# A change to a kernel

A Trainium2 kernel in raw Bass. Each change is traced through the code before it is run; then its result is given, and at the end why.

## The inputs

From the reference program:

~~~python
kernel_name = 'mk_xattn_seq_d2_seqx_r8_78e5ef'
~~~

The reference program's inputs, by name, type and shape:

~~~text
x: float32 [8, 256, 256]
ctx_2048: float32 [8, 1601, 256]
mask_Bx1xSxS2_ff0: float32 [8, 1, 256, 1601]
L0_xattn_Wq: float32 [256, 256]
L0_xattn_bq: float32 [256]
L0_xattn_Wk: float32 [256, 64]
L0_xattn_bk: float32 [64]
L0_xattn_Wv: float32 [256, 64]
L0_xattn_bv: float32 [64]
L0_xattn_Wo: float32 [256, 256]
L0_xattn_bo: float32 [256]
L0_xattn_gamma: float32 [256]
L0_xattn_beta: float32 [256]
L1_xattn_ln1_w: float32 [256]
L1_xattn_ln1_b: float32 [256]
L1_xattn_ln2_w: float32 [256]
L1_xattn_ln2_b: float32 [256]
L1_xattn_maa_x: float32 [256]
L1_xattn_maa_w1: float32 [256, 160]
L1_xattn_maa_w2: float32 [5, 32, 256]
L1_xattn_maa_stack: float32 [1, 5, 256]
L1_xattn_time_decay: float32 [256]
L1_xattn_td_w1: float32 [256, 64]
L1_xattn_td_w2: float32 [64, 256]
L1_xattn_u: float32 [32, 8, 1]
L1_xattn_Wr: float32 [256, 256]
L1_xattn_Wk: float32 [256, 256]
L1_xattn_Wv: float32 [256, 256]
L1_xattn_Wg: float32 [256, 256]
L1_xattn_Wo: float32 [256, 256]
L1_xattn_gn_w: float32 [256]
L1_xattn_gn_b: float32 [256]
L1_xattn_ffn_maa_k: float32 [256]
L1_xattn_ffn_maa_r: float32 [256]
L1_xattn_Wfk: float32 [256, 256]
L1_xattn_Wfr: float32 [256, 256]
L1_xattn_Wfv: float32 [256, 256]
~~~

## The kernel

This version passes the check below. Parts that the changes do not touch are left out, as marked.

~~~python
from contextlib import ExitStack
from math import prod
import concourse.bass as bass
from concourse import mybir
F32, BF16, I32 = mybir.dt.float32, mybir.dt.bfloat16, mybir.dt.int32
ACT, ALU, AX = mybir.ActivationFunctionType, mybir.AluOpType, mybir.AxisListType
P = 128
B, L, S, E = 8, 256, 1601, 256
NH, KV, HD = 32, 8, 8
G = NH // KV
EC, LC = E // P, L // P
NC = -(-S // P)
WIDTH = [min(P, S - P * c) for c in range(NC)]
NK = 4
PIECE = [(0, 401), (401, 400), (801, 400), (1201, 400)]
SCALE = float(HD) ** -0.5
# ... lines 17 to 19 left out
SHIFT_ROW = len(Q_PARTS) * HD
ROWS = 96
RANGE, HEADROOM = 110.0, 45.0
GQ = 2
TILES = GQ * NC * 4
STEPS = GQ * NC
UNITS = G * LC * NK
TB = 2
T = TB * L
TC = T // P
# ... lines 30 to 36 stand in the diff
    def __init__(self, ctx, nc, name, per=1):
        self.sem, self.per = ctx.enter_context(nc.semaphore(name)), per
    def at(self, turn, k=None):
        return turn * self.per + (self.per if k is None else k)
    def before(self, turn, k=None):
        return turn * self.per + ((self.per if k is None else k) - self.per)
class Carver:
    def __init__(self, arena, start=0):
        self.arena, self.pos = arena, start
    def take(self, *shape, dt=F32, parts=P):
        n = prod(shape)
        words = n if dt == F32 else -(-n // 2)
        ap = self.arena[0:parts, self.pos:self.pos + words]
        self.pos += words
        assert self.pos <= self.arena.shape[1], (self.pos, self.arena.shape)
        if dt != F32:
            ap = ap.bitcast(dt)[:, 0:n]
        if len(shape) > 1:
            names = "abcd"[:len(shape)]
            ap = ap.rearrange(f"p ({' '.join(names)}) -> p {' '.join(names)}", **dict(zip(names, shape)))
        return ap
def build(nc, dram, out):
    ctx = ExitStack()
    with ctx:
        def sb(name, shape, dt=F32):
            return ctx.enter_context(nc.sbuf_tensor(name, shape, dt))
        def sig(name, per=1):
            return Signal(ctx, nc, name, per)
        k_parts_d = nc.dram_tensor("k_parts", [B, 3, KV * HD, S], BF16).ap()
        q_parts_d = nc.dram_tensor("q_parts", [B, 3, E, L], BF16).ap()
        shift_d = nc.dram_tensor("shift_parts", [B, 3, NH, L], BF16).ap()
        ident = sb("ident", [P, P])
        pick = sb("pick", [P, HD, P])
        gather = sb("gather", [P, HD, P])
        heads = sb("heads", [P, 32])
        block = sb("block", [P, P])
        ones = sb("ones", [P, P])
        w_kv = sb("w_kv", [P, EC, P])
        w_q = sb("w_q", [P, EC, E])
        w_o = sb("w_o", [P, EC, E])
        b_kv = sb("b_kv", [P, 1])
        chan = sb("chan", [P, len(CHANNEL_VECTORS), EC])
        rows = sb("rows", [P, 3, E])
        w1 = sb("w1", [P, EC, 160])
        w2 = sb("w2", [P, 4, E])
        w2_last = sb("w2_last", [32, E])
        td1 = sb("td1", [P, EC, 64])
        td2 = sb("td2", [64, E])
        wsq = {n: sb("w_" + n, [P, EC, E]) for n in SQUARE_WEIGHTS}
        first_rows = sb("first_rows", [P, EC, B, 2])
        s_init = sb("s_init", [P, EC, B, HD])
# ... lines 88 to 106 stand in the diff
        kv32 = in_a.take(S)
        k_parts = in_a.take(3, S, dt=BF16, parts=64)
        k_rest = in_a.take(S, parts=64)
        kv_sq = in_a.take(S)
        q32 = in_a.take(EC, L)
# ... lines 112 to 120 stand in the diff
        v_aug = [in_b.take(NC, 4, HD + 1) for _ in range(GQ)]
        r_den = in_b.take(G * LC, 4)
        attn = in_b.take(LC, E)
        attn_t = in_b.take(EC, L)
        x_rows = in_b.take(LC, E)
        y0 = in_b.take(LC, E)
        row_max = in_b.take(LC, NH)
        gap = in_b.take(LC, NH)
        reach = in_b.take(LC, NH)
        reach_sq = in_b.take(LC, NH)
        over = in_b.take(2)
        neg_shift = in_b.take(LC * NH)
        shift32 = in_b.take(P, parts=64)
        shift_rest = in_b.take(P, parts=64)
        shift_parts = in_b.take(3, P, dt=BF16, parts=64)
        partial_max = in_b.take(G, LC, NK)
        zeros = in_b.take(512)
        psum = ctx.enter_context(nc.psum_tensor("psum", [P, 8, 512], F32))
# ... lines 139 to 141 left out
        kv_proj, q_proj = sig("kv_proj", NK), sig("q_proj", EC)
        kv_biased, q_scaled = sig("kv_biased", NK), sig("q_scaled", EC)
        k_high, k_r1, k_mid, k_low = sig("k_high"), sig("k_r1"), sig("k_mid"), sig("k_low")
        q_high, q_r1, q_mid, q_low = sig("q_high"), sig("q_r1"), sig("q_mid"), sig("q_low")
        kv_squared, q_squared = sig("kv_squared"), sig("q_squared")
# ... lines 147 to 156 stand in the diff
        full_in = sig("full_in", 208)
        full_scored, full_reduced = sig("full_scored", KV * UNITS), sig("full_reduced", KV * UNITS)
        full_joined = sig("full_joined", KV)
        shift_neg, shift_turned, shift_kept = sig("shift_neg"), sig("shift_turned"), sig("shift_kept")
        shift_step, shift_split, shift_out = sig("shift_step", 3), sig("shift_split"), sig("shift_out", 32)
        b_in = [sig(f"b_in{g}", 208) for g in range(GQ)]
        b_mask_in, b_x_in = sig("b_mask_in", 16), sig("b_x_in", 16)
        v_copied = [sig(f"v_copied{g}", 2) for g in range(GQ)]
        scored = sig("scored", TILES)
        weighted = [sig(f"weighted{g}", NC) for g in range(GQ)]
# ... lines 167 to 169 left out
        o_kept, o_turned, o_normed = sig("o_kept", GQ), sig("o_turned", GQ), sig("o_normed", GQ)
        den_inverted = sig("den_inverted", GQ)
        attn_turned, attn_kept, wo_done = sig("attn_turned"), sig("attn_kept"), sig("wo_done")
        bo_added, x0_ready = sig("bo_added"), sig("x0_ready")
        def const_loads():
# ... lines 175 to 185 left out
            for n, name in enumerate(["L0_xattn_bo", "L0_xattn_gamma", "L0_xattn_beta"]):
                yield rows[:, n, :], c[name].rearrange("(a n) -> a n", a=1).broadcast_to([P, E])
# ... lines 188 to 202 left out
        pa_kv = [psum[:, n, :] for n in range(NK)]
        pa_q = psum[:, 4, :].rearrange("p (c l) -> p c l", c=EC)
# ... lines 205 to 212 stand in the diff
        p_shift = psum[0:64, 7, 0:128]
        ps = [psum[:, 2 * s:2 * s + 2, :].rearrange("p a n -> p (a n)") for s in range(2)]
        po = psum[:, 4:6, :]
        pt = psum[:, 6:8, :].rearrange("p a (b n) -> p (a b) n", n=P)
        p_wo = psum[:, 7, :].rearrange("p (c n) -> p c n", c=LC)
        in_c = Carver(arena)
        xn = in_c.take(TC, E)
        xa = in_c.take(EC, TB, L + 1)
        sx = in_c.take(EC, TB, L)
        mix = in_c.take(EC, TB, L)
        h_a = in_c.take(T)
        h_b = in_c.take(T, parts=32)
        tmp = [in_c.take(EC, TB, L) for _ in range(2)]
        xm = [in_c.take(EC, TB, L) for _ in range(5)]
        k_c, v_c, r_c, g_c = (in_c.take(EC, TB, L) for _ in range(4))
        w_c = in_c.take(EC, TB, L + 1)
        td_h = in_c.take(T, parts=64)
        a_c = [in_c.take(EC, TB, L + 1) for _ in range(2)]
        s_c = [in_c.take(EC, TB, L + 1) for _ in range(2)]
        y_c = [in_c.take(EC, TB, L) for _ in range(2)]
# ... lines 233 to 249 stand in the diff
        xxx_done, xxx_used, xm_ready = sig("xxx_done", 5), sig("xxx_used", 5), sig("xm_ready", 5)
        td1_done, td1_ready, td2_done, w_log_ready, w_ready = (
# ... lines 252 to 256 left out
        v_spread, v_spread_used = sig("v_spread", HD), sig("v_spread_used", HD)
        s_ready, y_ready, y_used = sig("s_ready", HD), sig("y_ready", HD), sig("y_used", HD)
# ... lines 259 to 266 left out
        def pair(n):
            return psum[:, 2 * n:2 * n + 2, :].rearrange("p e (b l) -> p e b l", b=TB)
        def pair_rows(n):
            return psum[:, 2 * n:2 * n + 2, :].rearrange("p a (t n) -> p (a t) n", n=E)
# ... lines 271 to 285 stand in the diff
              .then_inc(landed.sem, 16)
        @block_ctx.sync
        def _(sp):
            sp.wait_ge(zeroed.sem, 2)
            for dst, src in consts:
                sp.dma_start(dst, src).then_inc(const_in.sem, 16)
            with sp.Fori(0, B) as b:
                sp.wait_ge(q_proj.sem, q_proj.at(b, 0))
                sp.dma_start(ctx_t, dram["ctx_t"][bass.ds(b, 1)].rearrange("a (c p) s -> p (a c) s", p=P))\
                  .then_inc(a_in.sem, 16)
                sp.dma_start(x_t, dram["x_t"][bass.ds(b, 1)].rearrange("a (c p) l -> p (a c) l", p=P))\
# ... lines 297 to 299 left out
            sp.wait_ge(stacks_cleared.sem, 1)
            for g in range(GQ):
# ... lines 302 to 325 stand in the diff
            with sp.Fori(0, B) as b:
                load_group(b, 0)
                general = sp.value_load(flags[0:1, bass.ds(b, 1)], min_val=0, max_val=1)
# ... lines 329 to 335 left out
                sp.dma_start(x_rows, dram["x"][bass.ds(b, 1)].rearrange("a (c p) n -> p (a c) n", p=P))\
                  .then_inc(b_x_in.sem, 16)
            with sp.Fori(0, NPAIR) as i:
                sp.wait_ge(out_ready.sem, out_ready.at(i))
                sp.dma_start(out[bass.ds(i, 1)].rearrange("a t p n -> p (a t) n"), y_out).then_inc(out_stored.sem, 16)
            sp.wait_ge(out_stored.sem, out_stored.at(NPAIR - 1))
        @block_ctx.gpsimd
        def _(pool):
# ... lines 344 to 349 stand in the diff
                pool.dma_start(k_parts_d[bass.ds(b, 1)].rearrange("a t d s -> d (a t) s"), k_parts)\
                    .then_inc(parts_out.sem, 16)
                pool.wait_ge(q_low.sem, q_low.at(b))
                for c in range(EC):
                    dst = q_parts_d[bass.ds(b, 1), :, P * c:P * c + P, :]
                    pool.dma_start(dst.rearrange("a t p l -> p (a t) l"), q_parts[:, :, c, :]).then_inc(parts_out.sem, 16)
            with pool.Fori(0, B) as b:
                pool.wait_ge(shift_split.sem, shift_split.at(b))
                for c in range(LC):
                    dst = shift_d[bass.ds(b, 1), :, :, P * c:P * c + P]
                    pool.dma_start(dst.rearrange("a t h l -> h (a t) l"), shift_parts[NH * c:NH * c + NH, :, :])\
                        .then_inc(shift_out.sem, 16)
            pool.wait_ge(parts_out.sem, parts_out.at(B - 1))
# ... lines 363 to 369 stand in the diff
                    src = v_all[:, bass.ds(b, 1), :, 32 * g:32 * g + 32]
                    nc.gpsimd.tensor_copy(
                        v_aug[g][:, 0:NC - 1, :, 0:HD],
                        src[:, :, 0:NC - 1, :].rearrange("p a c (j d) -> p (a c) j d", d=HD)).then_inc(v_copied[g].sem, 1)
                    nc.gpsimd.tensor_copy(
# ... lines 375 to 380 stand in the diff
                    nc.gpsimd.tensor_tensor(xm[f], tmp[n % 2], xa[:, :, :, 1:L + 1], ALU.add).then_inc(xm_ready.sem, 1)
                for j in range(HD):
                    if j == 1:
                        pool.wait_ge(out_stored.sem, out_stored.at(i, 0))
                    if j >= 2:
# ... lines 386 to 391 stand in the diff
            act.wait_ge(zeroed.sem, 2)
            with act.Fori(0, B) as b:
# ... lines 394 to 396 left out
                for n, (at, w) in enumerate(PIECE):
                    act.wait_ge(kv_proj.sem, kv_proj.at(b, n + 1))
                    nc.scalar.activation(kv32[:, at:at + w], pa_kv[n][:, 0:w], ACT.Identity, bias=b_kv[:, 0:1])\
# ... lines 400 to 411 left out
            def exp_tiles(b, first):
                for n in range(TILES):
                    step, j = n // 4, n % 4
                    c = step % NC
                    if j == 0 and step < 2 and not first:
                        act.wait_ge(weighted[GQ - 1].sem, weighted[GQ - 1].before(b, NC - 1 + step))
# ... lines 418 to 422 left out
                    nc.scalar.activation(probs[step % 2][j][0:w, :], ps[n % 2][0:w, :], ACT.Exp).then_inc(exped.sem, 1)
# ... lines 424 to 433 stand in the diff
                    nc.scalar.activation(xa[:, e, :, 1:L + 1], pair(0)[:, e], ACT.Identity, bias=vec("ln1_b", e),
                                         scale=vec("ln1_w", e)).then_inc(xa_ready.sem, 1)
                act.wait_ge(h_done.sem, h_done.at(i))
                nc.scalar.activation(h_a, psum[:, 2, :], ACT.Tanh).then_inc(h_ready.sem, 1)
                nc.scalar.activation(h_b, psum[0:32, 3, :], ACT.Tanh).then_inc(h_ready.sem, 1)
                act.wait_ge(td1_done.sem, td1_done.at(i))
                nc.scalar.activation(td_h, psum[0:64, 6, :], ACT.Tanh).then_inc(td1_ready.sem, 1)
                act.wait_ge(k_done.sem, k_done.at(i))
                nc.scalar.activation(k_c, pair(0), ACT.Copy).then_inc(k_ready.sem, 1)
                act.wait_ge(vc_done.sem, vc_done.at(i))
                nc.scalar.activation(v_c, pair(1), ACT.Copy).then_inc(vc_ready.sem, 1)
                act.wait_ge(r_done.sem, r_done.at(i))
                nc.scalar.activation(r_c, pair(2), ACT.Copy).then_inc(r_ready.sem, 1)
                act.wait_ge(xm_ready.sem, xm_ready.at(i))
                act.wait_ge(td2_done.sem, td2_done.at(i))
                for e in range(EC):
                    last = nc.scalar.activation(w_log[:, e], pair(3)[:, e], ACT.Exp, bias=vec("time_decay", e))
                last.then_inc(w_log_ready.sem, 1)
                act.wait_ge(w_log_ready.sem, w_log_ready.at(i))
                nc.scalar.activation(w_c[:, :, :, 1:L + 1], w_log, ACT.Exp, scale=-1.0).then_inc(w_ready.sem, 1)
                act.wait_ge(g_done.sem, g_done.at(i))
                nc.scalar.activation(g_tanh, pair(0), ACT.Tanh, scale=0.5).then_inc(gt_ready.sem, 1)
# ... lines 456 to 464 stand in the diff
                                         scale=vec("ln2_w", e)).then_inc(xc_ready.sem, 1)
                act.wait_ge(kk_done.sem, kk_done.at(i))
                nc.scalar.activation(kk_relu, pair(2), ACT.Relu).then_inc(kk_relued.sem, 1)
# ... lines 468 to 472 left out
        def _(pe):
            def mm(dst, lhsT, rhs, start=True, stop=True):
                return nc.tensor.matmul(dst, lhsT, rhs, start=start, stop=stop)
            pe.wait_ge(const_in.sem, ALL_CONST)
            pe.wait_ge(zeroed.sem, 2)
            with pe.Fori(0, B) as b:
                pe.wait_ge(a_in.sem, a_in.at(b))
                pe.wait_ge(kv_biased.sem, kv_biased.at(b, 0))
                for n, (at, w) in enumerate(PIECE):
                    for e in range(EC):
                        last = mm(pa_kv[n][:, 0:w], w_kv[:, e, :], ctx_t[:, e, at:at + w], e == 0, e == EC - 1)
                    last.then_inc(kv_proj.sem, 1)
                pe.wait_ge(q_scaled.sem, q_scaled.at(b, 0))
                for m in range(EC):
                    for e in range(EC):
                        last = mm(pa_q[:, m, :], w_q[:, e, P * m:P * m + P], x_t[:, e, :], e == 0, e == EC - 1)
# ... lines 489 to 491 left out
                for c, w in enumerate(WIDTH):
# ... lines 493 to 499 stand in the diff
                        mm(pa_qn[:, at:at + 16], q_sq[:, m, P * lc:P * lc + P], heads[:, 0:16])
                pe.wait_ge(kv_squared.sem, kv_squared.at(b))
# ... lines 502 to 521 stand in the diff
                pe.wait_ge(flagged.sem, flagged.at(b))
                general = pe.value_load(flags[0:1, bass.ds(b, 1)], min_val=0, max_val=1)
                with pe.If(general > 0):
                    for g in range(GQ):
                        with pe.Fori(0, 4) as t:
                            pe.wait_ge(full_in.sem, full_in.at(b))
                            for u in range(UNITS):
                                hd, lc, n = u // (LC * NK), u // NK % LC, u % NK
                                at, w = PIECE[n]
                                base = b * full_reduced.per + g * 4 * UNITS + t * UNITS
# ... lines 532 to 538 stand in the diff
                with pe.Else():
                    pe.sem_inc(full_scored.sem, full_scored.per)
# ... lines 541 to 546 stand in the diff
            last.then_inc(acc_cleared.sem, 1)
            def score_tile(b, n, with_mask):
                g, step, j = n // (TILES // GQ), n // 4, n % 4
                c, slot = step % NC, ps[n % 2]
                w = WIDTH[c]
                if n % (TILES // GQ) == 0:
                    pe.wait_ge(b_in[g].sem, b_in[g].at(b))
                pe.wait_ge(exped.sem, exped.at(b, max(n - 1, 0)))
                for half in range(2):
                    last = mm(slot[0:w, 512 * half:512 * half + 512], k_stack[g][:, j, P * c:P * c + w],
                              q_stack[g][:, 4 * j + 2 * half:4 * j + 2 * half + 2, :], True, not with_mask)
                if with_mask:
                    for at in range(0, G * L, P):
                        lc = at // P % LC
                        last = mm(slot[0:w, at:at + P], mask_sb[:, lc, P * c:P * c + w], ident[:, :], False, True)
# ... lines 562 to 584 left out
            def turn_attention(n):
                pe.wait_ge(o_normed.sem, GQ * n)
# ... lines 587 to 649 left out
            def per_chunk(n, weight, x, done, start=True, stop=True):
                for e in range(EC):
                    last = mm(flat(pair(n))[:, e, :], weight, flat(x)[:, e, :], start, stop)
                last.then_inc(done.sem, 1)
            with pe.Fori(0, NPAIR) as i:
# ... lines 655 to 675 left out
                for e in range(EC):
                    last = mm(psum[0:64, 6, :], td1[:, e, :], flat(xm[1])[:, e, :], e == 0, e == EC - 1)
# ... lines 678 to 680 left out
                product(0, wsq["Wk"], xm[0], k_done)
                pe.wait_ge(td1_ready.sem, td1_ready.at(i))
                for m in range(EC):
                    last = mm(flat(pair(3))[:, m, :], td2[:, P * m:P * m + P], td_h)
# ... lines 685 to 687 left out
                product(1, wsq["Wv"], xm[2], vc_done)
                pe.wait_ge(xxx_used.sem, xxx_used.at(i, 5))
                pe.wait_ge(xm_ready.sem, xm_ready.at(i, 4))
                product(2, wsq["Wr"], xm[3], r_done)
                pe.wait_ge(k_ready.sem, k_ready.at(i))
                pe.wait_ge(xm_ready.sem, xm_ready.at(i, 5))
                product(0, wsq["Wg"], xm[4], g_done)
# ... lines 695 to 701 stand in the diff
                        pe.wait_ge(g_ready.sem, g_ready.at(i))
                    elif j == 2:
                        pe.wait_ge(bonus_ready.sem, bonus_ready.at(i))
                    elif j < HD:
# ... lines 706 to 716 stand in the diff
                per_chunk(1, block[:, :], d_sq, o_var)
                pe.wait_ge(og_ready.sem, og_ready.at(i))
                product_rows(0, og, wsq["Wo"], x1_done)
# ... lines 720 to 728 left out
        def _(dve):
            for g in range(GQ):
                nc.vector.memset(k_stack[g][0:3, :, :], 1.0)
# ... lines 732 to 737 stand in the diff
                dve.wait_ge(q_squared.sem, q_squared.at(b, 0))
                dve.wait_ge(q_proj.sem, q_proj.at(b))
                for m in range(EC):
                    nc.vector.tensor_scalar(q32[:, m, :], pa_q[:, m, :], vec("bq", m), SCALE, ALU.add, ALU.mult)\
# ... lines 742 to 747 left out
                nc.vector.tensor_copy(v_all[:, bass.ds(b, 1), 0:NC - 1, :].rearrange("p a c d -> p (a c) d"),
                                      pa_v[:, 0:NC - 1, :]).then_inc(v_kept.sem, 1)
                w = WIDTH[-1]
                nc.vector.tensor_copy(v_all[0:w, bass.ds(b, 1), NC - 1, :], pa_v[0:w, NC - 1:NC, :])\
                  .then_inc(v_kept.sem, 1)
                dve.wait_ge(k_mid.sem, k_mid.at(b))
                nc.vector.tensor_tensor(k_parts[:, 2, :], k_rest, k_parts[:, 1, :], ALU.subtract).then_inc(k_low.sem, 1)
                dve.wait_ge(q_mid.sem, q_mid.at(b))
# ... lines 756 to 782 stand in the diff
                for n in range(KV):
                    dve.wait_ge(sub_scored.sem, sub_scored.at(b, n + 1))
                    nc.vector.tensor_reduce(row_max.rearrange("p c h -> p h c")[:, G * n:G * n + G, :],
                                            pm[n % 2].rearrange("p (h c) k -> p h c k", c=LC), AX.X, ALU.max)\
                      .then_inc(sub_reduced.sem, 1)
                dve.wait_ge(sub_reduced.sem, sub_reduced.at(b))
                nc.vector.tensor_scalar(reach, row_max, RANGE, 0.0, ALU.add, ALU.max).then_inc(a2_step.sem, 1)
                dve.wait_ge(a2_step.sem, a2_step.at(b, 1))
                nc.vector.tensor_tensor(reach_sq, reach, reach, ALU.mult).then_inc(a2_step.sem, 1)
                dve.wait_ge(a2_step.sem, a2_step.at(b, 2))
                nc.vector.tensor_tensor(gap, upper[:, bass.ds(b, 1), :, :].rearrange("p a c h -> p (a c) h"), reach_sq,
                                        ALU.subtract).then_inc(a2_step.sem, 1)
                dve.wait_ge(a2_step.sem, a2_step.at(b, 3))
                nc.vector.tensor_reduce(over[:, 0:1], gap, AX.XY, ALU.max).then_inc(a2_step.sem, 1)
# ... lines 797 to 799 left out
                nc.vector.scalar_tensor_tensor(over[:, 1:2], mask_max[:, bass.ds(b, 1)], 0.0, over[:, 0:1], ALU.is_gt,
                                               ALU.add).then_inc(over_counted.sem, 1)
                dve.wait_ge(over_summed.sem, over_summed.at(b))
                nc.vector.tensor_scalar(flags[0:1, bass.ds(b, 1)], p_over, 1.0, None, ALU.min).then_inc(flagged.sem, 1)
# ... lines 804 to 806 left out
                with dve.If(general > 0):
                    for g in range(GQ):
                        with dve.Fori(0, 4) as t:
                            base = b * full_scored.per + g * 4 * UNITS + t * UNITS
                            for u in range(UNITS):
                                hd, lc, n = u // (LC * NK), u // NK % LC, u % NK
                                dve.wait_ge(full_scored.sem, base + (u + 1))
                                nc.vector.tensor_reduce(partial_max[:, hd, lc, n:n + 1], psum[:, u % 4, 0:PIECE[n][1]],
                                                        AX.X, ALU.max).then_inc(full_reduced.sem, 1)
# ... lines 816 to 825 left out
                nc.vector.tensor_scalar(neg_shift, row_max.rearrange("p c h -> p (c h)"), HEADROOM, -1.0, ALU.add,
                                        ALU.mult).then_inc(shift_neg.sem, 1)
# ... lines 828 to 843 left out
            def norm_output(n, g):
                dve.wait_ge(o_turned.sem, n + 1)
                t = pt.rearrange("p u (j d) -> p u j d", d=32)
                nc.vector.reciprocal(r_den, t[:, :, :, HD]).then_inc(den_inverted.sem, 1)
# ... lines 848 to 871 left out
            with dve.Fori(1, B) as b:
                finish_element(b)
                keep_output(b + 1, 0)
                norm_output(b * GQ, 0)
            finish_element(B)
            n_between = [0]
            def after(ins):
                n_between[0] += 1
                ins.then_inc(between.sem, 1)
                dve.wait_ge(between.sem, n_between[0])
            def all_moments():
                for t in range(B * LC):
                    last = nc.vector.bn_stats(stats_all[:, t, :], x0_all[:, t, :])
                after(last)
                for t in range(B * LC):
                    last = nc.vector.bn_aggr(moments_all[:, t, :], stats_all[:, t, :])
# ... lines 888 to 895 stand in the diff
            after(last)
            gamma, beta = (rows[:, n:n + 1, :].broadcast_to([P, B * LC, E]) for n in (1, 2))
# ... lines 898 to 905 stand in the diff
                def link(ins):
                    n_step[0] += 1
                    ins.then_inc(c_step.sem, 1)
                    dve.wait_ge(c_step.sem, c_step.at(i, n_step[0]))
                def token_before(which):
                    return nc.vector.tensor_copy(xa[:, :, :, 0], first_rows[:, :, bass.ds(i * TB, TB), which])
                def differences():
                    link(nc.vector.tensor_tensor(sx.rearrange("p e b l -> p (e b) l"),
                                                 xa[:, :, :, 0:L].rearrange("p e b l -> p (e b) l"),
                                                 xa[:, :, :, 1:L + 1].rearrange("p e b l -> p (e b) l"), ALU.subtract))
                def shift_mix(dst, name, done):
                    for e in range(EC):
                        last = nc.vector.scalar_tensor_tensor(dst[:, e], sx[:, e], vec(name, e), xa[:, e, :, 1:L + 1],
                                                              ALU.mult, ALU.add)
                    last.then_inc(done.sem, 1)
                for t in range(TC):
                    row = bass.ds(i * TC + t, 1)
# ... lines 923 to 950 left out
                for j in range(HD):
                    if j >= 2:
                        dve.wait_ge(s_ready.sem, s_ready.at(i, j - 1))
                    nc.vector.tensor_copy(a_c[j % 2][:, :, :, 0], s_init[:, :, bass.ds(i * TB, TB), j])
                    dve.wait_ge(v_spread.sem, v_spread.at(i, j + 1))
                    nc.vector.tensor_tensor(a_c[j % 2][:, :, :, 1:L + 1], k_c, pair((j + 2) % 3), ALU.mult)\
                      .then_inc(v_spread_used.sem, 1)
                    dve.wait_ge(v_spread_used.sem, v_spread_used.at(i, j + 1))
                    if j >= 2:
                        dve.wait_ge(y_ready.sem, y_ready.at(i, j - 1))
                    nc.vector.tensor_tensor_scan(s_c[j % 2].rearrange("p e b l -> p (e b l)"),
                                                 w_c.rearrange("p e b l -> p (e b l)"),
                                                 a_c[j % 2].rearrange("p e b l -> p (e b l)"), 0.0, ALU.mult, ALU.add)\
                      .then_inc(s_ready.sem, 1)
                dve.wait_ge(y_used.sem, y_used.at(i))
                nc.vector.tensor_tensor(o_c, pair(3), bonus, ALU.add).then_inc(o_ready.sem, 1)
                dve.wait_ge(o_ready.sem, o_ready.at(i))
# ... lines 968 to 976 stand in the diff
                nc.vector.scalar_tensor_tensor(flat(og), flat(d_c), 0.5, flat(g_c), ALU.mult, ALU.mult)\
                  .then_inc(og_ready.sem, 1)
                dve.wait_ge(x1_done.sem, x1_done.at(i))
                link(nc.vector.tensor_tensor(x1, pair_rows(0), x0_all[:, bass.ds(i * TC, TC), :], ALU.add))
                for t in range(TC):
                    last = nc.vector.bn_stats(stats_c[:, t, :], x1[:, t, :])
                link(last)
                nc.vector.memset(idle[:, :], 0.0)
# ... lines 985 to 992 stand in the diff
                last.then_inc(xn2_ready.sem, 1)
                link(token_before(0))
# ... lines 995 to 1000 left out
                link(nc.vector.scalar_tensor_tensor(ff, rr_tanh, 1.0, pair_rows(0), ALU.add, ALU.mult))
                nc.vector.scalar_tensor_tensor(y_out, ff, 0.5, x1, ALU.mult, ALU.add).then_inc(out_ready.sem, 1)
                assert n_step[0] == C_STEPS, n_step
# ... lines 1004 to 1048 left out
~~~

## The check

Each version is built for the chip and then run in the instruction-level simulator with its race detector on. The run must end, and the outputs must be finite and agree with the reference within bounds. A version can fail by a data race, a semaphore race, a deadlock, NaN or inf, wrong values, a read of memory that it has not written, or a refusal by the build. The simulator fills memory that was never written with NaN and refuses most reads of bytes that still belong to an earlier tile.

## Change 1, to the kernel above

~~~diff
--- before.py
+++ after.py
@@ -30,7 +30,7 @@
 NPAIR = B // TB
 CHANNEL_VECTORS = ["bq", "ln1_w", "ln1_b", "ln2_w", "ln2_b", "maa_x", "s0", "s1", "s2", "s3", "s4",
                    "time_decay", "u", "gn_w", "gn_b", "ffn_maa_k", "ffn_maa_r"]
-C_STEPS = 11
+C_STEPS = 9
 MIX_ORDER = [1, 0, 2, 3, 4]
 SQUARE_WEIGHTS = ["Wr", "Wk", "Wv", "Wg", "Wo", "Wfk", "Wfr", "Wfv"]
 class Signal:
@@ -88,19 +88,24 @@
         v_all = sb("v_all", [P, B, NC, KV * HD])
         mask_sb = sb("mask_sb", [P, LC, S])
         x0_all = sb("x0_all", [P, B * LC, E])
+        k_tops = sb("k_tops", [P, B])
         upper = sb("upper", [P, B, LC, NH])
         mask_max = sb("mask_max", [P, B])
         flags = sb("flags", [1, B], I32)
-        eps = sb("eps", [P, 2])
         stats_all = sb("stats_all", [P, B * LC, 6])
         moments_all = sb("moments_all", [P, B * LC, 2])
-        std_all = sb("std_all", [P, B * LC])
         rstd_all = sb("rstd_all", [P, B * LC])
+        eps = sb("eps", [P, 2])
+        minus_half = sb("minus_half", [P, T])
         idle = sb("idle", [1, 1])
         arena = sb("arena", [P, 27000])
         stacks = Carver(arena)
         k_stack = [stacks.take(4, S, dt=BF16, parts=ROWS) for _ in range(GQ)]
         q_stack = [stacks.take(4 * G, L, dt=BF16, parts=ROWS) for _ in range(GQ)]
+        at_end = Carver(arena, arena.shape[1] - 2 * GQ * 256)
+        k_sub = [[at_end.take(4, P, dt=BF16, parts=ROWS) for _ in range(GQ)] for _ in range(2)]
+        in_x0 = Carver(x0_all[:, :, :].rearrange("p r n -> p (r n)"))
+        q_sub = [q_stack, [in_x0.take(4 * G, L, dt=BF16, parts=ROWS) for _ in range(GQ)]]
         in_a = Carver(arena, stacks.pos)
         ctx_t = in_a.take(EC, S)
         x_t = in_a.take(EC, L)
@@ -112,9 +117,10 @@
         q_parts = in_a.take(3, EC, L, dt=BF16)
         q_rest = in_a.take(EC, L)
         q_sq = in_a.take(EC, L)
-        k_max = in_a.take(4)
-        k_max_row = in_a.take(32)
-        k_max_all = in_a.take(KV)
+        k_extra = in_a.take(1)
+        k_row = in_a.take(32)
+        k_diagonal = in_a.take(B, KV)
+        k_max_all = in_a.take(B, KV)
         in_b = Carver(arena, stacks.pos)
         probs = [[in_b.take(G * L) for _ in range(4)] for _ in range(2)]
         o_raw = [in_b.take(G * L) for _ in range(GQ)]
@@ -147,10 +153,11 @@
         v_turned, v_kept = sig("v_turned"), sig("v_kept", 2)
         normed, k_reduced, k_turned = sig("normed"), sig("k_reduced"), sig("k_turned")
         k_first = sig("k_first", 2)
+        norms_kept = sig("norms_kept")
         k_joined, k_spread, k_spread_in = sig("k_joined"), sig("k_spread"), sig("k_spread_in")
         bound_in, mask_seen = sig("bound_in"), sig("mask_seen")
         parts_out = sig("parts_out", 48)
-        sub_in = [sig(f"sub_in{g}", 192) for g in range(GQ)]
+        sub_in = [[sig(f"sub_in{turn}{g}", 192) for g in range(GQ)] for turn in range(2)]
         sub_scored, sub_reduced = sig("sub_scored", KV), sig("sub_reduced", KV)
         a2_step = sig("a2_step", 5)
         over_counted, over_summed, flagged = sig("over_counted"), sig("over_summed"), sig("flagged")
@@ -205,8 +212,8 @@
         pa_v = psum[:, 5:7, :].rearrange("p a (c d) -> p (a c) d", d=KV * HD)
         pa_qn = psum[:, 7, 448:512]
         pa_kn = psum[:, 7, 0:401]
-        pa_kt = psum[0:1, 7, 0:128]
-        pa_ks = psum[:, 7, 128:160]
+        pa_kt = psum[0:B, 7, 0:128]
+        pa_ks = psum[:, 6, 0:B * KV]
         pm = [psum[:, 2 * s:2 * s + 2, :].rearrange("p a (b k) -> p (a b) k", k=P) for s in range(2)]
         pf = [psum[:, 2 * s:2 * s + 2, :] for s in range(2)]
         p_over = psum[0:1, 6, 0:1]
@@ -233,17 +240,18 @@
         stats_c = in_c.take(TC, 6)
         moments_c = in_c.take(TC, 2)
         rstd_c = in_c.take(TC)
-        std_c = in_c.take(TC)
         def as_rows(buf):
             return buf.rearrange("p e b l -> p (e b l)").rearrange("p (t n) -> p t n", n=E)
         g_tanh, w_log = mix, tmp[0]
         rk, bonus = tmp[0], tmp[1]
-        o_c, d_c, d_sq, rs_c, og = xm
+        o_c, d_c, d_sq, rstd_o, og = xm
         xk2, xr2, kk_relu, kk_c = k_c, r_c, v_c, xm[0]
         x1, y_out = as_rows(y_c[0]), as_rows(y_c[1])
         rr_tanh, ff = as_rows(xm[1]), as_rows(xm[2])
-        between, var_ready, std_ready = sig("between"), sig("var_ready"), sig("std_ready")
-        var2_ready, std2_ready, rs_ready = sig("var2_ready"), sig("std2_ready"), sig("rs_ready")
+        between, var_ready, rstd_ready = sig("between"), sig("var_ready"), sig("rstd_ready")
+        var2_ready, rstd2_ready = sig("var2_ready"), sig("rstd2_ready")
+        eps_added, eps2_added = sig("eps_added"), sig("eps2_added")
+        var_o_ready, rstd_o_ready = sig("var_o_ready"), sig("rstd_o_ready")
         c_step = sig("c_step", C_STEPS)
         xn_ready, xt_turned, xa_ready = sig("xn_ready"), sig("xt_turned"), sig("xa_ready", EC)
         mix_ready, h_done, h_ready = sig("mix_ready"), sig("h_done"), sig("h_ready", 2)
@@ -271,15 +279,15 @@
         def flat(ap):
             return ap.rearrange("p e b l -> p e (b l)")
         block_ctx = ctx.enter_context(nc.Block())
-        def load_keys(sp, b, g, n_keys, landed):
+        def load_keys(sp, b, g, n_keys, dst, landed):
             for r, part in enumerate(K_PARTS):
                 src = k_parts_d[bass.ds(b, 1), part, 32 * g:32 * g + 32, 0:n_keys]
-                sp.dma_start(k_stack[g][HD * r:HD * r + HD, :, 0:n_keys],
+                sp.dma_start(dst[g][HD * r:HD * r + HD, :, 0:n_keys],
                              src.rearrange("a (t d) s -> d (a t) s", d=HD)).then_inc(landed.sem, 16)
-        def load_queries(sp, b, g, landed):
+        def load_queries(sp, b, g, dst, landed):
             for r, part in enumerate(Q_PARTS):
                 src = q_parts_d[bass.ds(b, 1), part, P * g:P * g + P, :]
-                sp.dma_start(q_stack[g][HD * r:HD * r + HD, :, :],
+                sp.dma_start(dst[g][HD * r:HD * r + HD, :, :],
                              src.rearrange("a (h d) l -> d (a h) l", d=HD)).then_inc(landed.sem, 16)
         def load_mask(sp, b, landed):
             sp.dma_start(mask_sb[:, :, :], dram["mask"][bass.ds(b, 1)].rearrange("a (c p) s -> p (a c) s", p=P))\
@@ -302,24 +310,36 @@
                 sp.dma_start(k_stack[g][SHIFT_ROW:SHIFT_ROW + 3, :, :], k_stack[g][0:3, :, :]).then_inc(ones_in.sem, 16)
             sp.wait_ge(ones_in.sem, 32)
             sp.wait_ge(parts_out.sem, parts_out.at(B - 1))
-            with sp.Fori(0, B) as b:
-                sp.wait_ge(shift_neg.sem, shift_neg.at(b, 0))
+            sp.wait_ge(norms_kept.sem, B)
+            def load_first(b, turn):
                 for g in range(GQ):
-                    load_keys(sp, b, g, P, sub_in[g])
-                    load_queries(sp, b, g, sub_in[g])
+                    load_keys(sp, b, g, P, k_sub[turn], sub_in[turn][g])
+                    load_queries(sp, b, g, q_sub[turn], sub_in[turn][g])
+            def load_full(b):
                 sp.wait_ge(flagged.sem, flagged.at(b))
                 general = sp.value_load(flags[0:1, bass.ds(b, 1)], min_val=0, max_val=1)
                 with sp.If(general > 0):
                     for g in range(GQ):
-                        load_keys(sp, b, g, S, full_in)
+                        load_keys(sp, b, g, S, k_stack, full_in)
                     load_mask(sp, b, full_in)
                 with sp.Else():
                     sp.sem_inc(full_in.sem, full_in.per)
+            load_first(0, 0)
+            load_first(1, 1)
+            load_full(0)
+            with sp.Fori(1, B // 2) as i:
+                sp.wait_ge(shift_neg.sem, i * 2 - 1)
+                load_first(i * 2, 0)
+                load_full(i * 2 - 1)
+                sp.wait_ge(shift_neg.sem, i * 2)
+                load_first(i * 2 + 1, 1)
+                load_full(i * 2)
+            load_full(B - 1)
             sp.wait_ge(shift_out.sem, shift_out.at(B - 1))
             def load_group(b, g):
                 sp.wait_ge(weighted[g].sem, weighted[g].at(b, 0))
-                load_keys(sp, b, g, S, b_in[g])
-                load_queries(sp, b, g, b_in[g])
+                load_keys(sp, b, g, S, k_stack, b_in[g])
+                load_queries(sp, b, g, q_stack, b_in[g])
                 sp.dma_start(q_stack[g][SHIFT_ROW:SHIFT_ROW + 3, :, :],
                              shift_d[bass.ds(b, 1), :, 16 * g:16 * g + 16, :].rearrange("a t h l -> (a t) h l"))\
                   .then_inc(b_in[g].sem, 16)
@@ -344,6 +364,7 @@
             nc.gpsimd.memset(w2[:, :, :], 0.0).then_inc(zeroed.sem, 1)
             nc.gpsimd.memset(eps[:, 0:1], EPS0)
             nc.gpsimd.memset(eps[:, 1:2], EPS1)
+            nc.gpsimd.memset(minus_half[:, :], -0.5)
             nc.gpsimd.memset(ones[:, :], 1.0).then_inc(zeroed.sem, 1)
             with pool.Fori(0, B) as b:
                 pool.wait_ge(k_low.sem, k_low.at(b))
@@ -363,7 +384,7 @@
             for g in range(GQ):
                 last = nc.gpsimd.memset(v_aug[g][:, :, :, HD:HD + 1], 1.0)
             last.then_inc(set_up.sem, 1)
-            pool.wait_ge(bound_in.sem, bound_in.at(B - 1))
+            pool.wait_ge(norms_kept.sem, norms_kept.at(B - 1))
             with pool.Fori(0, B) as b:
                 for g in range(GQ):
                     pool.wait_ge(weighted[g].sem, weighted[g].at(b, 0))
@@ -375,6 +396,13 @@
                         v_aug[g][0:WIDTH[-1], NC - 1, :, 0:HD],
                         src[0:WIDTH[-1], :, NC - 1, :].rearrange("p a (j d) -> p (a j) d", d=HD))\
                         .then_inc(v_copied[g].sem, 1)
+            for n in range(2):
+                pool.wait_ge(var_ready.sem, n + 1)
+                nc.gpsimd.tensor_tensor(rstd_all[:, :], moments_all[:, :, 1], eps[:, n:n + 1].broadcast_to([P, B * LC]),
+                                        ALU.add).then_inc(eps_added.sem, 1)
+                pool.wait_ge(eps_added.sem, n + 1)
+                nc.gpsimd.tensor_tensor(rstd_all[:, :], rstd_all[:, :], minus_half[:, 0:B * LC], ALU.pow)\
+                    .then_inc(rstd_ready.sem, 1)
             with pool.Fori(0, NPAIR) as i:
                 for n, f in enumerate(MIX_ORDER):
                     pool.wait_ge(xxx_used.sem, xxx_used.at(i, n + 1))
@@ -386,6 +414,14 @@
                         pool.wait_ge(y_used.sem, y_used.at(i, j - 1))
                     pool.wait_ge(s_ready.sem, s_ready.at(i, j + 1))
                     nc.gpsimd.tensor_tensor(y_c[j % 2], r_c, s_c[j % 2][:, :, :, 0:L], ALU.mult).then_inc(y_ready.sem, 1)
+                pool.wait_ge(var_o_ready.sem, var_o_ready.at(i))
+                nc.gpsimd.tensor_tensor(flat(rstd_o), flat(rstd_o), minus_half[:, :].rearrange("p (a n) -> p a n", a=1)
+                                        .broadcast_to([P, EC, T]), ALU.pow).then_inc(rstd_o_ready.sem, 1)
+                pool.wait_ge(var2_ready.sem, var2_ready.at(i))
+                nc.gpsimd.tensor_tensor(rstd_c, moments_c[:, :, 1], eps[:, 1:2].broadcast_to([P, TC]), ALU.add)\
+                    .then_inc(eps2_added.sem, 1)
+                pool.wait_ge(eps2_added.sem, eps2_added.at(i))
+                nc.gpsimd.tensor_tensor(rstd_c, rstd_c, minus_half[:, 0:TC], ALU.pow).then_inc(rstd2_ready.sem, 1)
         @block_ctx.scalar
         def _(act):
             act.wait_ge(const_in.sem, ALL_CONST)
@@ -424,10 +460,6 @@
             exp_tiles(0, True)
             with act.Fori(1, B) as b:
                 exp_tiles(b, False)
-            for n in range(2):
-                act.wait_ge(var_ready.sem, n + 1)
-                nc.scalar.activation(std_all[:, :], moments_all[:, :, 1], ACT.Sqrt, bias=eps[:, n:n + 1])\
-                  .then_inc(std_ready.sem, 1)
             with act.Fori(0, NPAIR) as i:
                 act.wait_ge(xt_turned.sem, xt_turned.at(i))
                 for e in range(EC):
@@ -456,9 +488,7 @@
                 act.wait_ge(d_ready.sem, d_ready.at(i))
                 nc.scalar.activation(d_sq, d_c, ACT.Square).then_inc(d_squared.sem, 1)
                 act.wait_ge(o_var.sem, o_var.at(i))
-                nc.scalar.activation(rs_c, pair(1), ACT.Sqrt, bias=eps[:, 1:2]).then_inc(rs_ready.sem, 1)
-                act.wait_ge(var2_ready.sem, var2_ready.at(i))
-                nc.scalar.activation(std_c, moments_c[:, :, 1], ACT.Sqrt, bias=eps[:, 1:2]).then_inc(std2_ready.sem, 1)
+                nc.scalar.activation(rstd_o, pair(1), ACT.Identity, bias=eps[:, 1:2]).then_inc(var_o_ready.sem, 1)
                 act.wait_ge(xt2_turned.sem, xt2_turned.at(i))
                 for e in range(EC):
                     nc.scalar.activation(xa[:, e, :, 1:L + 1], pair(1)[:, e], ACT.Identity, bias=vec("ln2_b", e),
@@ -493,7 +523,7 @@
                     last = mm(pa_v[0:w, c, :], kv32[64:128, P * c:P * c + w], ident[64:128, 64:128])
                 last.then_inc(v_turned.sem, 1)
                 pe.wait_ge(q_squared.sem, q_squared.at(b))
-                pe.wait_ge(bound_in.sem, bound_in.at(b, 0))
+                pe.wait_ge(norms_kept.sem, norms_kept.at(b, 0))
                 for lc in range(LC):
                     for m in range(EC):
                         at = lc * NH + m * 16
@@ -502,20 +532,22 @@
                 for n, (at, w) in enumerate(PIECE):
                     last = mm(pa_kn[32 * n:32 * n + 32, 0:w], heads[:, :], kv_sq[:, at:at + w])
                 last.then_inc(normed.sem, 1)
-                pe.wait_ge(k_reduced.sem, k_reduced.at(b))
-                mm(pa_kt, k_max[:, 0:1], ident[:, :]).then_inc(k_turned.sem, 1)
-                pe.wait_ge(k_joined.sem, k_joined.at(b))
-                mm(pa_ks, ones[0:1, :], k_max_row[0:1, :]).then_inc(k_spread.sem, 1)
-            with pe.Fori(0, B) as b:
+            pe.wait_ge(k_reduced.sem, B)
+            pe.wait_ge(norms_kept.sem, B)
+            mm(pa_kt, k_tops[:, :], ident[:, :]).then_inc(k_turned.sem, 1)
+            pe.wait_ge(k_joined.sem, 2)
+            mm(pa_ks, ones[0:B, :], k_diagonal[0:B].rearrange("p b h -> p (b h)")).then_inc(k_spread.sem, 1)
+            def shift_of(i, turn, q_sub, k_sub):
+                b = i * 2 + turn
                 for n in range(KV):
                     g, t = n // 4, n % 4
                     if t == 0:
-                        pe.wait_ge(sub_in[g].sem, sub_in[g].at(b))
+                        pe.wait_ge(sub_in[turn][g].sem, sub_in[turn][g].at(i))
                     pe.wait_ge(sub_reduced.sem, sub_reduced.at(b, max(n - 1, 0)))
                     for hd in range(G):
                         for lc in range(LC):
-                            last = mm(pm[n % 2][:, LC * hd + lc, :], q_stack[g][:, G * t + hd, P * lc:P * lc + P],
-                                      k_stack[g][:, t, 0:P])
+                            last = mm(pm[n % 2][:, LC * hd + lc, :], q_sub[g][:, G * t + hd, P * lc:P * lc + P],
+                                      k_sub[g][:, t, 0:P])
                     last.then_inc(sub_scored.sem, 1)
                 pe.wait_ge(over_counted.sem, over_counted.at(b))
                 mm(p_over, over[:, 1:2], ones[:, 0:1]).then_inc(over_summed.sem, 1)
@@ -532,7 +564,7 @@
                                 pe.wait_ge(full_reduced.sem, base + max(u - 3, 0))
                                 mm(psum[:, u % 4, 0:w], ident[:, :], mask_sb[:, lc, at:at + w], True, False)
                                 mm(psum[:, u % 4, 0:w],
-                                   q_stack[g][:, bass.ds(t * G + hd, 1), P * lc:P * lc + P].rearrange("p a l -> p (a l)"),
+                                   q_sub[g][:, bass.ds(t * G + hd, 1), P * lc:P * lc + P].rearrange("p a l -> p (a l)"),
                                    k_stack[g][:, bass.ds(t, 1), at:at + w].rearrange("p a s -> p (a s)"),
                                    False, True).then_inc(full_scored.sem, 1)
                     pe.wait_ge(full_joined.sem, full_joined.at(b))
@@ -541,6 +573,9 @@
                 pe.wait_ge(shift_split.sem, shift_split.at(b, 0))
                 pe.wait_ge(shift_neg.sem, shift_neg.at(b))
                 mm(p_shift, neg_shift, ident[:, :]).then_inc(shift_turned.sem, 1)
+            with pe.Fori(0, B // 2) as i:
+                for turn in range(2):
+                    shift_of(i, turn, q_sub[turn], k_sub[turn])
             pe.wait_ge(set_up.sem, 2)
             for half in range(2):
                 last = mm(po[:, half, :], zeros[:, 0:P], zeros)
@@ -695,7 +730,7 @@
                 pe.wait_ge(vc_ready.sem, vc_ready.at(i))
                 pe.wait_ge(rk_ready.sem, rk_ready.at(i))
                 per_chunk(1, block[:, :], rk, rk_summed)
-                for j in range(HD + 1):
+                for j in range(HD + 2):
                     if j == 0:
                         pe.wait_ge(r_ready.sem, r_ready.at(i))
                     elif j == 1:
@@ -706,11 +741,11 @@
                         pe.wait_ge(v_spread_used.sem, v_spread_used.at(i, j - 2))
                     if j < HD:
                         per_chunk((j + 2) % 3, pick[:, j, :], v_c, v_spread)
-                    if j == 1:
+                    if j == 2:
                         pe.wait_ge(w_log_ready.sem, w_log_ready.at(i))
-                    if j:
-                        pe.wait_ge(y_ready.sem, y_ready.at(i, j))
-                        per_chunk(3, gather[:, j - 1, :], y_c[(j - 1) % 2], y_used, j == 1, j == HD)
+                    if j >= 2:
+                        pe.wait_ge(y_ready.sem, y_ready.at(i, j - 1))
+                        per_chunk(3, gather[:, j - 2, :], y_c[j % 2], y_used, j == 2, j == HD + 1)
                 pe.wait_ge(o_ready.sem, o_ready.at(i))
                 per_chunk(0, block[:, :], o_c, o_mean)
                 pe.wait_ge(d_squared.sem, d_squared.at(i))
@@ -732,6 +767,9 @@
                 for p0 in (32, 64):
                     nc.vector.memset(k_stack[g][p0:p0 + 32, :, :], 0.0)
                     last = nc.vector.memset(q_stack[g][p0:p0 + 32, :, :], 0.0)
+                    nc.vector.memset(q_sub[1][g][p0:p0 + 32, :, :], 0.0)
+                    for turn in range(2):
+                        last = nc.vector.memset(k_sub[turn][g][p0:p0 + 32, :, :], 0.0)
             last.then_inc(stacks_cleared.sem, 1)
             dve.wait_ge(const_in.sem, ALL_CONST)
             with dve.Fori(0, B) as b:
@@ -756,27 +794,35 @@
                 nc.vector.tensor_tensor(q_parts[:, 2, :, :], q_rest, q_parts[:, 1, :, :], ALU.subtract)\
                   .then_inc(q_low.sem, 1)
                 dve.wait_ge(normed.sem, normed.at(b))
-                nc.vector.tensor_reduce(k_max[:, 0:1], pa_kn[:, 0:400], AX.X, ALU.max).then_inc(k_first.sem, 1)
-                nc.vector.tensor_copy(k_max[0:32, 1:2], pa_kn[0:32, 400:401]).then_inc(k_first.sem, 1)
+                nc.vector.tensor_reduce(k_tops[:, bass.ds(b, 1)], pa_kn[:, 0:400], AX.X, ALU.max)\
+                  .then_inc(k_first.sem, 1)
+                nc.vector.tensor_copy(k_extra[0:32], pa_kn[0:32, 400:401]).then_inc(k_first.sem, 1)
                 dve.wait_ge(k_first.sem, k_first.at(b))
-                nc.vector.tensor_tensor(k_max[0:32, 0:1], k_max[0:32, 0:1], k_max[0:32, 1:2], ALU.max)\
+                nc.vector.tensor_tensor(k_tops[0:32, bass.ds(b, 1)], k_tops[0:32, bass.ds(b, 1)], k_extra[0:32], ALU.max)\
                   .then_inc(k_reduced.sem, 1)
+                nc.vector.tensor_copy(upper[:, bass.ds(b, 1), :, :].rearrange("p a c h -> p (a c h)"), pa_qn)\
+                  .then_inc(norms_kept.sem, 1)
                 dve.wait_ge(a_mask_in.sem, a_mask_in.at(b))
                 nc.vector.tensor_reduce(mask_max[:, bass.ds(b, 1)], mask_sb[:, :, :], AX.XY, ALU.max,
                                         apply_absolute_value=True).then_inc(mask_seen.sem, 1)
-                dve.wait_ge(k_turned.sem, k_turned.at(b))
-                nc.vector.tensor_reduce(k_max_row[0:1, :], pa_kt.rearrange("p (n r) -> p r n", n=NK), AX.X, ALU.max)\
-                  .then_inc(k_joined.sem, 1)
-                dve.wait_ge(k_spread.sem, k_spread.at(b))
-                nc.vector.tensor_copy(k_max_all, pa_ks[:, 0:KV]).then_inc(k_spread_in.sem, 1)
-                dve.wait_ge(k_spread_in.sem, k_spread_in.at(b))
-                for lc in range(LC):
-                    last = nc.vector.tensor_tensor(
-                        upper[:, bass.ds(b, 1), lc, :].rearrange("p a (g h) -> p (a g) h", h=G),
-                        pa_qn[:, NH * lc:NH * lc + NH].rearrange("p (g h) -> p g h", h=G),
-                        k_max_all.rearrange("p (g h) -> p g h", h=1).broadcast_to([P, KV, G]), ALU.mult)
-                last.then_inc(bound_in.sem, 1)
-            dve.wait_ge(bound_in.sem, bound_in.at(B - 1))
+            dve.wait_ge(k_turned.sem, 1)
+            nc.vector.tensor_reduce(k_row[0:B], pa_kt.rearrange("p (n r) -> p r n", n=NK), AX.X, ALU.max)\
+              .then_inc(k_joined.sem, 1)
+            dve.wait_ge(k_joined.sem, 1)
+            nc.vector.tensor_tensor(k_diagonal[0:B], k_row[0:B, 0:KV].rearrange("p (a h) -> p a h", a=1).broadcast_to([B, B, KV]),
+                                    ident[0:B, 0:B].rearrange("p (b a) -> p b a", a=1).broadcast_to([B, B, KV]),
+                                    ALU.mult).then_inc(k_joined.sem, 1)
+            dve.wait_ge(k_spread.sem, 1)
+            nc.vector.tensor_copy(k_max_all.rearrange("p b h -> p (b h)"), pa_ks).then_inc(k_spread_in.sem, 1)
+            dve.wait_ge(k_spread_in.sem, 1)
+            dve.wait_ge(norms_kept.sem, B)
+            for lc in range(LC):
+                q_norms = upper[:, :, lc, :].rearrange("p b (g h) -> p b g h", h=G)
+                last = nc.vector.tensor_tensor(
+                    q_norms, q_norms, k_max_all.rearrange("p b (g h) -> p b g h", h=1).broadcast_to([P, B, KV, G]),
+                    ALU.mult)
+            last.then_inc(bound_in.sem, 1)
+            dve.wait_ge(bound_in.sem, 1)
             dve.wait_ge(parts_out.sem, parts_out.at(B - 1))
             nc.vector.memset(zeros, 0.0).then_inc(set_up.sem, 1)
             with dve.Fori(0, B) as b:
@@ -888,8 +934,7 @@
                 last.then_inc(var_ready.sem, 1)
             dve.wait_ge(x0_ready.sem, x0_ready.at(B - 1))
             all_moments()
-            dve.wait_ge(std_ready.sem, 1)
-            after(nc.vector.reciprocal(rstd_all[:, :], std_all[:, :]))
+            dve.wait_ge(rstd_ready.sem, 1)
             for t in range(B * LC):
                 last = nc.vector.tensor_scalar(x0_all[:, t, :], x0_all[:, t, :], moments_all[:, t, 0:1],
                                                rstd_all[:, t:t + 1], ALU.subtract, ALU.mult)
@@ -898,8 +943,7 @@
             after(nc.vector.tensor_tensor(x0_all[:, :, :], x0_all[:, :, :], gamma, ALU.mult))
             after(nc.vector.tensor_tensor(x0_all[:, :, :], x0_all[:, :, :], beta, ALU.add))
             all_moments()
-            dve.wait_ge(std_ready.sem, 2)
-            after(nc.vector.reciprocal(rstd_all[:, :], std_all[:, :]))
+            dve.wait_ge(rstd_ready.sem, 2)
             nc.vector.memset(w_c[:, :, :, 0:1], 0.0)
             with dve.Fori(0, NPAIR) as i:
                 n_step = [0]
@@ -968,9 +1012,8 @@
                 dve.wait_ge(o_mean.sem, o_mean.at(i))
                 nc.vector.tensor_tensor(d_c, o_c, pair(0), ALU.subtract).then_inc(d_ready.sem, 1)
                 dve.wait_ge(d_ready.sem, d_ready.at(i))
-                dve.wait_ge(rs_ready.sem, rs_ready.at(i))
-                link(nc.vector.reciprocal(rs_c, rs_c))
-                link(nc.vector.tensor_tensor(o_c, d_c, rs_c, ALU.mult))
+                dve.wait_ge(rstd_o_ready.sem, rstd_o_ready.at(i))
+                link(nc.vector.tensor_tensor(o_c, d_c, rstd_o, ALU.mult))
                 for e in range(EC):
                     last = nc.vector.tensor_scalar(d_c[:, e], o_c[:, e], vec("gn_w", e), vec("gn_b", e), ALU.mult, ALU.add)
                 link(last)
@@ -985,8 +1028,7 @@
                 for t in range(TC):
                     last = nc.vector.bn_aggr(moments_c[:, t, :], stats_c[:, t, :])
                 last.then_inc(var2_ready.sem, 1)
-                dve.wait_ge(std2_ready.sem, std2_ready.at(i))
-                link(nc.vector.reciprocal(rstd_c, std_c))
+                dve.wait_ge(rstd2_ready.sem, rstd2_ready.at(i))
                 for t in range(TC):
                     last = nc.vector.tensor_scalar(xn[:, t, :], x1[:, t, :], moments_c[:, t, 0:1], rstd_c[:, t:t + 1],
                                                    ALU.subtract, ALU.mult)
~~~

### Trace

1. Diff in order.
- `C_STEPS` 11 to 9.
- New SBUF: `k_tops`, `minus_half`. `std_all` is dropped.
- `k_sub` at the arena's end; `q_sub[1]` inside `x0_all`.
- `k_max*` become `k_extra`, `k_row`, `k_diagonal`, `k_max_all` per batch.
- `norms_kept` added; `sub_in` becomes 2x2. `pa_kt` is 8 rows of bank 7, `pa_ks` is bank 6 columns 0:64.
- `std_c` is dropped; `rs_c` becomes `rstd_o`, with new rstd signals.
- SP: loads take `dst`, prefetched by turn.
- Pool: `minus_half`, `norms_kept` wait, and pow for every rstd.
- ACT: Sqrt removed, `Identity` plus eps for `rstd_o`.
- PE: key norms turned once; `shift_of` unrolled by two; gather lags two steps.
- DVE: extra memsets, norms copy, diagonal, in-place `upper`, reciprocals removed.

2. Space. In KiB-limit terms the sum is close, so bytes per partition: arena 108000; ident, pick, gather, heads, block, ones 9856; w_kv, w_q, w_o 5120; b_kv, chan, rows 3212; w1, w2, w2_last, td1, td2 7936; eight square weights 16384; first_rows, s_init 640; v_all 26624; mask_sb 12808; x0_all 16384; upper 2048; small ones about 684; minus_half 2048. Total about 211744. The Trainium skill gives about 208 KiB usable, 212992. About 1.2 KB remains; a few small tensors rounded up cost some hundred bytes. It fits narrowly.

3. Does `k_sub` overlap `in_a` or `in_b`? Stacks: 2·3202 + 2·2048 = 10500 words. `in_a` takes 13384, ending at 23884. `in_b` takes 14570, ending at 25070. `k_sub` starts at 27000 − 1024 = 25976. Disjoint. `in_c` is about 24100 words and is used after every shift. `q_sub[1]` needs 2·2048 = 4096 words; `x0_all` has 16·256 = 4096. Exact.

4. Who writes the new stacks' rows? DVE memsets rows 32:96 of `q_sub[1]` and both `k_sub`; DMAs fill 6·8 = 48 rows (192/16 = 12 loads per group, six each). Rows 48:96 are zero. `last` is the final `k_sub` memset, and `stacks_cleared` is waited by SP before its loads. The shift rows in the old stack were ones against zero queries, so zero on both sides gives the same score.

5. Prefetch reuse. i=1: `shift_neg >= 1` means element 0 finished; `load_first(2,0)` reuses turn 0, `load_full(1)` reuses `k_stack`, last read by element 0. Then `>= 2`: `load_first(3,1)` and `load_full(2)`. i=3 loads 6, full 5, 7, full 6. `load_full(7)` has no `shift_neg` wait; is it early? It waits `flagged.at(7)`, 8, which needs PE's `p_over` for element 7, behind PE's wait `shift_neg.at(6)`. Ordered. Does prefetch deadlock? `load_first(2i,0)` needs only a finished element, and `load_full` for the next element follows at once; PE's element 2i−1 inputs were loaded earlier. No cycle. `sub_in[turn][g].at(i)` = 192(i+1), and the next increments come only after that element is finished, so no early count.

6. Full path: the parameter `q_sub` is used with `k_stack`; `full_in` counts 12·16+16 = 208 as declared. Correct pair of buffers for odd elements too.

7. Norms. `pa_qn` for b waits `norms_kept >= b`, so DVE's copy of b−1 is complete before bank 7 is rewritten; the DVE `pa_kn` reads precede it on the in-order DVE queue. Is `k_extra` rewritten while its previous reader runs? DVE waits `normed(b)`, which PE signals after `norms_kept >= b`, later than the reading `k_reduced` op. Closed. After the loop PE waits `k_reduced >= 8` and `norms_kept >= 8` before writing `pa_kt`.

8. Values: `k_tops.T @ ident` is [8,128]; the max over n gives [8,32]; the diagonal holds k_row[p,h] where b=p; ones[0:8] sums it to [128,64], b-major, matching `k_max_all`. Bank 6 also held `pa_v` (832 columns over banks 5 and 6); its readers precede `k_joined` 2 on DVE. `p_over` later overwrites column 0, behind `over_counted`, after the `pa_ks` copy. `upper` times the bound in place is elementwise on identical patterns; its operands have three free dims, fitting three-dimensional patterns.

9. `in_b` overlap: `row_max` (23756..) covers `k_diagonal`; DVE waited `k_spread`, so PE had read it. `gap` covers `k_max_all`, and `bound_in` is waited. Pool's `v_aug` memset covers `kv_sq`/`q32`, but follows the pool loop on `shift_split` for every b. Closed.

10. `x0_all` writes belong to later DVE work, after all shifts. The old queries there are dead. `load_group` still follows `shift_out.at(B - 1)`.

11. Rstd on Pool. `eps_added` orders the add before the pow; operands are SBUF only, so the rule that GPSIMD cannot touch PSUM is respected: `pair(1)` is evacuated by ACT into `rstd_o` first. `minus_half` is [P,512], EC·T broadcast matches. n=1's rewrite of `rstd_all` waits `var_ready` 2, after DVE's first normalise. `moments_all` as a scalar is read after `rstd_ready`, so after bn_aggr. Variance plus eps is positive, so the power is finite. `C_STEPS`: two linked reciprocals vanish, 11−2 = 9.

12. Pool in the pair loop: after the y trips it waits `var_o_ready`, then `var2_ready`; DVE needs `rstd_o_ready` before `og`, `x1`, `var2_ready`. The order agrees. Next pair's `rstd_c` write follows `var2_ready(i+1)`, behind DVE's last reads.

13. Gather lag. j=2: spread 2 into pair 1 after `bonus_ready`, then `y_ready >= 1`, gather 0, `y_c[0]`, start. j=3: pair 2 after `v_spread_used >= 1`; gather 1 from `y_c[1]`. j=9: no spread, `y_ready >= 8`, gather 7, stop. Eight `y_used`. Pool's y2 waits `y_used >= 1` from PE's j=2, which needs only y0. DVE's j=3 needs spread 4, issued at PE j=3 after gather 0. No cycle. Pair 3 is first written at j=2 behind `w_log_ready`.

14. Some waits on `k_turned`, `k_spread` or `bound_in` could sit in the left-out ACT or SP lines; they cannot be checked here.

15. Forecast: a pass is expected. The riskiest access is the query stack inside `x0_all` with unguarded `load_full(B - 1)`, closed by `flagged.at(b)` behind PE's `shift_neg.at(b)`. Remaining doubt: the 1.2 KB of SBUF slack and `pow` on Pool, on which the Trainium skill does not say.

Verdict before the run: it passes the check (chance of passing: 77 in 100).

### Result

The version passed the check.

## Why change 1 passed

A near version failed with a semaphore race:

~~~text
SemaphoreRace: SP (I-136) increments semaphore 131:sub_in0 from 192 to 208 and is not ordered after PE (I-1691)'s wait for it >= 192, which can be met by SP (I-112) (incremented it to 16), SP (I-113) (incremented it to 32), SP (I-114) (incremented it to 48), SP (I-115) (incremented it to 64), SP (I-116) (incremented it to 80), SP (I-117) (incremented it to 96), SP (I-118) (incremented it to 112), SP (I-119) (incremented it to 128), SP (I-120) (incremented it to 144), SP (I-121) (incremented it to 160), SP (I-122) (incremented it to 176), SP (I-123) (incremented it to 192) and also by SP (I-113) (incremented it to 32), SP (I-114) (incremented it to 48), SP (I-115) (incremented it to 64), SP ( [cut]
~~~

From that version to this one:

~~~diff
--- before.py
+++ after.py
@@ -158,5 +158,5 @@
         bound_in, mask_seen = sig("bound_in"), sig("mask_seen")
         parts_out = sig("parts_out", 48)
-        sub_in = [sig(f"sub_in{g}", 192) for g in range(GQ)]
+        sub_in = [[sig(f"sub_in{turn}{g}", 192) for g in range(GQ)] for turn in range(2)]
         sub_scored, sub_reduced = sig("sub_scored", KV), sig("sub_reduced", KV)
         a2_step = sig("a2_step", 5)
@@ -314,6 +314,6 @@
             def load_first(b, turn):
                 for g in range(GQ):
-                    load_keys(sp, b, g, P, k_sub[turn], sub_in[g])
-                    load_queries(sp, b, g, q_sub[turn], sub_in[g])
+                    load_keys(sp, b, g, P, k_sub[turn], sub_in[turn][g])
+                    load_queries(sp, b, g, q_sub[turn], sub_in[turn][g])
             def load_full(b):
                 sp.wait_ge(flagged.sem, flagged.at(b))
@@ -538,9 +538,10 @@
             pe.wait_ge(k_joined.sem, 2)
             mm(pa_ks, ones[0:B, :], k_diagonal[0:B].rearrange("p b h -> p (b h)")).then_inc(k_spread.sem, 1)
-            def shift_of(b, q_sub, k_sub):
+            def shift_of(i, turn, q_sub, k_sub):
+                b = i * 2 + turn
                 for n in range(KV):
                     g, t = n // 4, n % 4
                     if t == 0:
-                        pe.wait_ge(sub_in[g].sem, sub_in[g].at(b))
+                        pe.wait_ge(sub_in[turn][g].sem, sub_in[turn][g].at(i))
                     pe.wait_ge(sub_reduced.sem, sub_reduced.at(b, max(n - 1, 0)))
                     for hd in range(G):
@@ -575,5 +576,5 @@
             with pe.Fori(0, B // 2) as i:
                 for turn in range(2):
-                    shift_of(i * 2 + turn, q_sub[turn], k_sub[turn])
+                    shift_of(i, turn, q_sub[turn], k_sub[turn])
             pe.wait_ge(set_up.sem, 2)
             for half in range(2):
~~~

The most fragile place is the new prefetch: `load_first(0, 0)` and `load_first(1, 1)` are issued with no wait between them, so two elements' loads are in flight together.

In the near version both raised `sub_in[g]`. Each element gives a group 12 DMAs of 16, so 192. I-112 to I-123 are the first twelve on `sub_in0`. I-136, which takes it from 192 to 208, is likely the first DMA of the second element for group 0 (group 1's twelve lie between). PE (I-1691) waits for 192, and the count could be met with I-136 in place of one of the first twelve; the message is cut before it shows the full second set.

The deciding rule is behind the message, that an increment which a wait does not count must be ordered after that wait or after the increments it counts, and the Trainium skill's DMA page agrees: one semaphore per in-flight slot.

The line that keeps it right is `sub_in = [[sig(f"sub_in{turn}{g}", 192) for g in range(GQ)] for turn in range(2)]`, with `sub_in[turn][g].at(i)`. A turn's next loads wait on `shift_neg`, which follows PE's wait on that turn's count. In the kernel before the change, `sp.wait_ge(shift_neg.sem, shift_neg.at(b, 0))` let only one element's loads fly.

The trace in hindsight. The forecast was right. Step 5 decided it: 192(i+1) per turn and group, with the next increments only after that element is finished.

Step 15 is false: "the query stack inside x0_all with unguarded `load_full(B - 1)`". `load_full` writes only `k_stack` and `mask_sb`; `q_sub[1]` is written by `load_first`. The wait that orders `load_full(7)` is PE's for element 6, as step 5 has it, not the one for its own b.

Step 10 rested on left-out lines for who writes `x0_all`, and step 14 names left-out lines too. The run settles, for build and simulator, the two doubts: 211744 bytes fit, and `pow` on Pool is accepted. Chip behaviour was not run.

To carry over. When a change prefetches a second element's DMAs before the first element's wait, check that every increment which that wait does not count is on another semaphore, or is ordered after that wait, or after the increments which that wait counts.
